# A change to a kernel

A Trainium2 kernel in raw Bass. Each change is traced through the code before it is run; then its result is given, and at the end why.

## The inputs

From the reference program:

~~~python
kernel_name = 'mk_hybrid_d1_jaxref_r4_ea9ce1'
~~~

The reference program's inputs, by name, type and shape:

~~~text
L0_attn_a_x: float32 [4, 1024, 512]
L0_attn_a_in_proj_w: float32 [2192, 512]
L0_attn_a_conv_w: float32 [1152, 4]
L0_attn_a_conv_b: float32 [1152]
L0_attn_a_dt_bias: float32 [16]
L0_attn_a_A_log: float32 [16]
L0_attn_a_D: float32 [16]
L0_attn_a_norm_w: float32 [1024]
L0_attn_a_out_proj_w: float32 [512, 1024]
L0_attn_b_in_proj_w: float32 [512, 2368]
L0_attn_b_conv_w: float32 [1280, 4]
L0_attn_b_conv_b: float32 [1280]
L0_attn_b_A_log: float32 [64]
L0_attn_b_D: float32 [64]
L0_attn_b_dt_bias: float32 [64]
L0_attn_b_norm_w: float32 [1024]
L0_attn_b_out_proj_w: float32 [1024, 512]
L0_ffn_in_gamma: float32 [512]
L0_ffn_in_beta: float32 [512]
L0_ffn_agg_w: float32 [512, 512]
L0_ffn_agg_b: float32 [512]
L0_ffn_pn_gamma: float32 [512]
L0_ffn_pn_beta: float32 [512]
L0_ffn_d1_w: float32 [512, 2048]
L0_ffn_d1_b: float32 [2048]
L0_ffn_d2_w: float32 [2048, 512]
L0_ffn_d2_b: float32 [512]
L0_ffn_bc_w: float32 [512, 512]
L0_ffn_bc_b: float32 [512]
L0_ffn_gate_w: float32 [512, 512]
L0_ffn_gate_b: float32 [512]
L0_ffn_out_gamma: float32 [512]
L0_ffn_out_beta: float32 [512]
~~~

## The kernel

This version passes the check below. Parts that the changes do not touch are left out, as marked.

~~~python
from contextlib import ExitStack
import concourse.bass as bass
from concourse import mybir
F32 = mybir.dt.float32
F32R = mybir.dt.float32r
BF16 = mybir.dt.bfloat16
ALU = mybir.AluOpType
ACT = mybir.ActivationFunctionType
P = 128
DM = 512
KD = DM // P
E = 1024
KE = E // P
BATCH, SEQ = 4, 1024
TOK = BATCH * SEQ
SUP = 256
NSUP = TOK // SUP
SUP_PER_BATCH = SEQ // SUP
# ... lines 19 to 23 left out
FREE = 2
EXP_LN_TABLE = "natural_log_exp_and_others"
STORED = 16
class Signals:
# ... lines 28 to 33 left out
    def clear(self, eng):
        for s in self.named.values():
            eng.sem_clear(s)
# ... lines 37 to 46 left out
class Mixer:
    def __init__(self, tag, heads, head_dim, state, eps, gate_scale, conv_scale, gate_first):
# ... lines 49 to 55 left out
        self.blocks = [(E + b * P, P) for b in range(KE + 2 * state // P)]
# ... lines 57 to 62 left out
def build_constants(nc, ctx, ffn):
# ... lines 64 to 90 left out
    with nc.Block() as block:
# ... lines 92 to 102 left out
        def _(pool):
# ... lines 104 to 132 left out
            c["steps"] = k[0]
        @block.vector
        def _(dve):
            dve.wait_ge(made, c["steps"])
# ... lines 137 to 148 left out
def mixer_phase(nc, sig, before, cfg, c, first_mixer, psum, x_src, x_dst, w):
    H, HP, N, NS = cfg.H, cfg.HP, cfg.N, cfg.slots
    NB = len(cfg.blocks)
    NSET, R, ND = cfg.sets, cfg.rows, cfg.copies
    FOLD = 2 * N == P
# ... lines 154 to 160 left out
    with ctx:
# ... lines 162 to 178 left out
        xnT = sb("xnT", [P, KD, SUP])
        pre = sb("pre", [P, NB, HALO + SUP])
        cv = sb("cv", [P, NB, SUP])
        xs = sb("xs", [P, KE, SUP])
        bcs = sb("bcs", [P, 2, SUP])
        z_raw = sb("z_raw", [P, KE, SUP])
        zs = sb("zs", [P, KE, SUP])
# ... lines 186 to 225 left out
        raw_ready = sig("raw_ready")
        nabs_ready = sig("nabs_ready")
        sp_ready = sig("sp_ready")
        tap_ready = sig("tap_ready")
        conv_done = sig("conv_done")
        halo_done = sig("halo_done")
        z_ready = sig("z_ready")
        silu_done = sig("silu_done")
        zs_done = sig("zs_done")
        xt_ready = sig("xt_ready")
        bt_ready = sig("bt_ready")
        aa_ready = sig("aa_ready")
        xdt_done = sig("xdt_done")
        cs3_ready = sig("cs3_ready")
        hilo_ready = sig("hilo_ready")
        gt_ready = sig("gt_ready")
        l_side_ready = sig("l_side_ready")
        rhs_ready = [sig("rhs0_ready"), sig("rhs1_ready")]
        lhs_ready = sig("lhs_ready")
        e3_ready = sig("e3_ready")
        kcol_ready = sig("kcol_ready")
        kept = sig("kept")
        folded = sig("folded")
        y1_ready = sig("y1_ready")
        skip_done = sig("skip_done")
        y1x_ready = sig("y1x_ready")
        xw_ready = sig("xw_ready")
        dec_done = sig("dec_done")
        state_ready = sig("state_ready")
        seg_full = sig("seg_full")
        exp_done = sig("exp_done")
        m_ready = sig("m_ready")
        ydiag_done = sig("ydiag_done")
        y1_added = sig("y1_added")
        yz_done = sig("yz_done")
        sq_done = sig("sq_done")
        rs_ready = sig("rs_ready")
        rv_ready = sig("rv_ready")
        r1_ready = sig("r1_ready")
        out_done = sig("out_done")
        def spread(names, slots):
            return [names[len(names) * s // slots:len(names) * (s + 1) // slots] for s in range(slots)]
        blocks = [f"blk{b}" for b in range(NB)]
        fill0, fill1 = spread(["dt"] + blocks, NS), spread(["z1", "z2"], NS)
        b_and_g = ["BG"] if FOLD else ["BT", "GT"]
# ... lines 271 to 278 stand in the diff
                steps += fill0[2 * p] if nxt else []
                steps += [f"seg0.{p + 1}"] if p + 1 < NP else []
                steps += fill0[2 * p + 1] if nxt else []
# ... lines 282 to 289 stand in the diff
                steps += fill1[2 * p + 1] if nxt else []
                if p + 1 == NP:
                    steps += (["small0"] if nxt else []) + state_steps(1)
                if p == 0:
                    steps += ["ident1"]
                steps += [f"ydiag1.{2 * p}", f"ydiag1.{2 * p + 1}"]
            return steps
        def unit_bank(p, k):
# ... lines 298 to 308 stand in the diff
        assert len(loop_uses) % 2 == 0
        assert first_uses[-2:] == loop_uses[-2:] == (["small0"] + state_steps(1))[-2:]
        class Section:
            def __init__(self, uses, base, parity, i, n, ln, before):
                self.uses, self.base, self.parity = uses, base, parity
                self.i, self.n, self.ln, self.before = i, n, ln, before
            def full(self, name):
                return self.base + self.uses.index(name) + 1
            def bank(self, name):
                return work[(self.parity + self.uses.index(name)) % 2]
        FIRST = len(pro_steps)
        LOOP = FIRST + len(first_uses)
        LAST = LOOP + (NSUP - 2) * len(loop_uses)
        def prologue():
            return Section(pro_steps, 0, 0, None, 0, 1, None)
        def first():
            return Section(first_uses, FIRST, FIRST % 2, 0, 1, 2, (pro_steps[-2:], None, 0))
        def body(r):
            return Section(loop_uses, r * len(loop_uses) + LOOP, LOOP % 2, r + 1, r + 2, r + 3,
                           (loop_uses[-2:], r, r + 1))
        def last_but_one():
            sec = body(NSUP - 3)
            sec.ln = None
            return sec
        def last():
            return Section(last_uses, LAST, LOOP % 2, NSUP - 1, None, None, (loop_uses[-2:], NSUP - 2, NSUP - 1))
        def epilogue():
            return Section(epi_steps, LAST + len(last_uses), (LOOP + len(last_uses)) % 2, NSUP, None, None,
                           (last_uses[-2:], NSUP - 1, None))
        def freed(eng, name, i, n):
            if name[:3] == "xnT":
                eng.wait_ge(xnT_ready, FREE + n * 2 + int(name[3]) + 1)
            elif name == "dt":
# ... lines 342 to 351 stand in the diff
                eng.wait_ge(bt_ready, FREE + i + 1)
            elif name == "BG":
                eng.wait_ge(bt_ready, FREE + i + 1)
                eng.wait_ge(gt_ready, i + 1)
            elif name == "sums":
                eng.wait_ge(cs3_ready, n + 1)
            elif name == "GT":
                eng.wait_ge(gt_ready, i + 1)
            elif name == "small0":
                eng.wait_ge(hilo_ready, FREE + n * 2 + 1)
            elif name == "small1":
                eng.wait_ge(hilo_ready, FREE + i * 2 + 2)
            elif name[:4] == "yoff":
                eng.wait_ge(y1_ready, FREE + i * 4 + 2 * int(name[4]) + "ab".index(name[5]) + 1)
            elif name[:5] == "state":
                eng.wait_ge(state_ready, FREE + i * 4 + 2 * int(name[5]) + (2 if FOLD else "ab".index(name[6]) + 1))
            elif name in ("rs0", "prs"):
                eng.wait_ge(rs_ready, FREE + i * 2 + (name == "rs0"))
            elif name in ("rt0", "prt"):
                eng.wait_ge(rv_ready, FREE + i * 2 + (name == "rt0"))
            elif name in ("out0", "pout"):
                eng.wait_ge(out_done, FREE + i * 2 + (name == "out0"))
            else:
                raise ValueError(name)
        with nc.Block() as block:
            @block.sync
            def _(sp):
                for s in stored:
                    sp.sem_inc(s, STORED)
                sp.dma_start(x_in[:], xs_src[0]).then_inc(x_loaded, 16)
                w_cols = w["in_proj"].rearrange("(t p) n -> p t n", p=P)
                sp.dma_start(w_in[:, :, E:], w_cols[:, :, E:]).then_inc(xbc_loaded, 16)
                sp.dma_start(w_in[:, :, 0:E], w_cols[:, :, 0:E]).then_inc(z_loaded, 16)
                sp.dma_start(w_out[:], w["out_proj"].rearrange("(k p) n -> p k n", p=P)).then_inc(out_loaded, 16)
                if first_mixer:
                    for b in range(4):
                        for q in range(4):
                            sp.dma_start(c["masks"][32 * q:32 * q + 32, b], c["masked_bf"][32 * b:32 * b + 32]
                                         ).then_inc(c["masks_loaded"], 16)
                def load_x(m):
                    sp.wait_ge(xn_ready, FREE + 2 * m)
                    sp.dma_start(x_in[:], xs_src[m]).then_inc(x_loaded, 16)
                def load_res(i, j):
                    sp.wait_ge(stored[j], STORED + 16 * i)
# ... lines 396 to 399 left out
                def step(i, m, prev, nxt):
                    if m is not None:
                        load_x(m)
                    if prev is not None:
                        store(prev, 1)
                    load_res(i, 1)
                    store(i, 0)
                    if nxt is not None:
                        load_res(nxt, 0)
                load_x(1)
                load_res(0, 0)
                before.clear(sp)
                step(0, 2, None, 1)
                with sp.Fori(0, NSUP - 3) as r:
                    step(r + 1, r + 3, r, r + 2)
                step(NSUP - 2, None, NSUP - 3, NSUP - 1)
                step(NSUP - 1, None, NSUP - 2, None)
                store(NSUP - 1, 1)
                for s in stored:
                    sp.wait_ge(s, STORED + 16 * NSUP)
            @block.tensor
            def _(pe):
                def project(dst, col, m):
                    for k in range(KD):
                        mm = nc.tensor.matmul(dst, w_in[:, k, col:col + m], xnT[:, k, :],
                                              start=(k == 0), stop=(k == KD - 1))
                    return mm
                def b_times_c(bank):
                    for j in range(2):
                        mm = nc.tensor.matmul(bank[:, GCOL + j * P:GCOL + (j + 1) * P], bcs[0:N, 0, j * P:(j + 1) * P],
                                              bcs[0:N, 1, j * P:(j + 1) * P], start=True, stop=True)
                    return mm
                def use(name, sec):
                    i, n = sec.i, sec.n
                    idx = sec.uses.index(name)
                    if idx >= 2:
                        freed(pe, sec.uses[idx - 2], i, n)
                    elif sec.before:
                        names, bi, bn = sec.before
                        freed(pe, names[idx], bi, bn)
                    bank = sec.bank(name)
                    if name[:3] == "xnT":
                        j = int(name[3])
                        pe.wait_ge(xn_ready, FREE + 2 * n + j + 1)
                        for k in range(KD):
                            mm = nc.tensor.transpose(bank[:, k * P:(k + 1) * P], xn[:, j, k * P:(k + 1) * P], ident[:])
                    elif name == "dt":
                        pe.wait_ge(xnT_ready, FREE + 2 * n + 2)
                        for j in range(2):
                            for k in range(KD):
                                mm = nc.tensor.matmul(bank[:, j * H:(j + 1) * H], xnT[:, k, j * P:(j + 1) * P],
                                                      w_in[:, k, cfg.dt_col:cfg.dt_col + H],
                                                      start=(k == 0), stop=(k == KD - 1))
                    elif name[:3] == "blk":
# ... lines 454 to 462 stand in the diff
                        for q in range(4):
                            mm = nc.tensor.transpose(bank[:, q * P:(q + 1) * P],
                                                     xs[:, half * 4 + q, j * P:(j + 1) * P], ident[:])
                    elif name in ("BT", "BG"):
                        pe.wait_ge(silu_done, FREE + 2 * i + 2)
                        for j in range(2):
                            mm = nc.tensor.matmul(bank[:, j * N:(j + 1) * N], bcs[0:N, 0, j * P:(j + 1) * P],
                                                  ident[0:N, 0:N], start=True, stop=True)
                        if name == "BG":
                            mm = b_times_c(bank)
                    elif name == "sums":
                        pe.wait_ge(aa_ready, n + 1)
                        for k, tri in enumerate((tri_le, tri_gt, ones)):
                            mm = nc.tensor.matmul(bank[:, k * 2 * H:(k + 1) * 2 * H], tri[:],
                                                  aa[:, 0, :, :, 0, :].rearrange("p j g e -> p (j g) e"),
                                                  start=True, stop=True)
                    elif name == "GT":
                        pe.wait_ge(silu_done, FREE + 2 * i + 2)
                        mm = b_times_c(bank)
                    elif name[:5] == "small":
                        j = int(name[5])
                        if j == 0:
                            pe.wait_ge(aa_ready, n + 1)
                        for k in range(NSET):
                            for d in range(ND):
                                mm = nc.tensor.matmul(bank[d * P // ND:(d + 1) * P // ND, k * P:(k + 1) * P],
                                                      aa[:, d, j, 4 * k:min(NS, 4 * k + 4)].rearrange(
                                                          "p g a e -> p (g a e)"), tri_le[:], start=True, stop=True)
                    elif name[:4] == "yoff":
                        j, q = int(name[4]), "ab".index(name[5])
                        pe.wait_ge(state_ready, FREE + 2 * (2 * i + j))
                        if FOLD:
                            c_half = bcs[N:P, 0, j * P:(j + 1) * P] if q else bcs[0:N, 1, j * P:(j + 1) * P]
                            mm = nc.tensor.matmul(bank[:, :], c_half, state[q * N:(q + 1) * N, :], start=True, stop=True)
                        else:
                            mm = nc.tensor.matmul(bank[:, :], bcs[0:N, 1, j * P:(j + 1) * P],
                                                  state[0:N, q * 512:(q + 1) * 512], start=True, stop=True)
                    elif name[:5] == "state":
                        j = int(name[5])
                        pe.wait_ge(xw_ready, FREE + 2 * i + j + 1)
                        if FOLD:
                            for q in range(2):
                                mm = nc.tensor.matmul(bank[q * N:(q + 1) * N, :], bt[:, j, :],
                                                      xw[:, q * 512:(q + 1) * 512], start=True, stop=True)
                        else:
                            q = "ab".index(name[6])
                            mm = nc.tensor.matmul(bank[0:N, :], bt[:, j, :], xw[:, q * 512:(q + 1) * 512],
                                                  start=True, stop=True)
                    elif name in ("rs0", "prs"):
                        pe.wait_ge(sq_done, FREE + 2 * (2 * i + (name == "rs0")))
                        for b in range(KE):
                            q = b % 4
                            mm = nc.tensor.matmul(bank[32 * q:32 * q + 32, 0:P], ones[:, 0:32], sq[:, b, :],
                                                  start=(b < 4), stop=(b >= 4))
                    elif name in ("rt0", "prt"):
                        pe.wait_ge(rs_ready, FREE + 2 * i + (name == "rt0"))
                        mm = nc.tensor.matmul(bank[:, 0:1], rs[:], c["quad_row"][:], start=True, stop=True)
                    else:
                        pe.wait_ge(yz_done, FREE + 2 * (2 * i + (name == "out0")))
                        for k in range(KE):
                            mm = nc.tensor.matmul(bank[:, :], yz[:, k, :], w_out[:, k, :],
                                                  start=(k == 0), stop=(k == KE - 1))
                    mm.then_inc(work_full, 1)
                def seg_unit(tile, p):
# ... lines 527 to 529 left out
                    for k in range(4):
                        slot, half, r = unit_bank(p, k)
                        nc.tensor.matmul(seg[k // 2][:, (k % 2) * 512:(k % 2 + 1) * 512], c["lhs"][r:r + 32, p // 2, :],
                                         c["rhs"][p // 2][r:r + 32, 4 * half:4 * half + 4, :].rearrange("p h l -> p (h l)"),
# ... lines 534 to 540 left out
                                                  start=False, stop=True, skip_group_check=True)
                            if b == 0 and k % 2 == 1:
                                mm.then_inc(seg_full, 1)
                def ydiag_slot(tile, j, s):
                    pe.wait_ge(m_ready, FREE + tile * NS + s + 1)
                    if PADDED:
                        for e in range(2):
                            slot, odd, _ = unit_bank(s // 2, 2 * (s % 2) + e)
                            for q in range(4):
                                mm = nc.tensor.matmul(ybank[32 * q:32 * q + 32, slot * P:(slot + 1) * P],
                                                      xdt[:, j, 4 * slot + q, 16 * odd:16 * odd + 32],
                                                      decay[:, slot_buffer(j, s), 4 * e + q, :],
                                                      start=False, stop=True, skip_group_check=True)
                    else:
                        for b in range(4):
                            for q in range(2):
                                mm = nc.tensor.matmul(ybank[64 * q:64 * q + 64, (4 * s + b) * P:(4 * s + b + 1) * P],
                                                      xdt[:, j, 8 * s + 2 * b + q, :],
                                                      decay[:, slot_buffer(j, s), 4 * q + b, :],
                                                      start=False, stop=True, skip_group_check=True)
                    mm.then_inc(ydiag_done, 1)
                def ident_add(tile):
                    pe.wait_ge(y1x_ready, FREE + tile + 1)
                    pe.wait_ge(yz_done, FREE + 2 * tile)
                    if not cfg.gate_first:
                        pe.wait_ge(sq_done, FREE + 2 * tile)
                    for b in range(KE):
                        mm = nc.tensor.matmul(ybank[:, b * P:(b + 1) * P], y1[:, b * P:(b + 1) * P], ident[:],
                                              start=(b % 4 == 0), stop=False, is_transpose=True,
                                              skip_group_check=True)
                    mm.then_inc(y1_added, 1)
                def run(sec, steps):
                    for name in steps:
                        if is_use(name):
                            use(name, sec)
                        elif name[:5] == "ident":
                            ident_add(2 * sec.i + int(name[5]))
                        else:
                            kind, s = name.split(".")
                            j = int(kind[-1])
                            if kind[:3] == "seg":
                                seg_unit(2 * sec.i + j, int(s))
                            else:
                                if s == "0":
                                    pe.wait_ge(xdt_done, FREE + 2 * sec.i + j + 1)
# ... lines 586 to 594 stand in the diff
                with pe.Fori(0, NSUP - 3) as r:
                    run(body(r), schedule(True, True))
                run(last_but_one(), schedule(True, True))
                run(last(), schedule(True, False))
                run(epilogue(), epi_steps)
            @block.scalar
            def _(act):
                steps = Steps()
                def link(ins):
                    ins.then_inc(a_chain, 1)
                    act.wait_ge(a_chain, steps.next())
                def xnT_copy(sec, j):
                    act.wait_ge(work_full, sec.full(f"xnT{j}"))
                    nc.scalar.copy(xnT[:, :, j * P:(j + 1) * P],
                                   sec.bank(f"xnT{j}")[:, :].rearrange("p (k t) -> p k t", k=KD)
                                   ).then_inc(xnT_ready, 1)
                def softplus(sec):
                    act.wait_ge(nabs_ready, sec.n + 1)
                    link(nc.scalar.activation(sp_e[:], sp_e[:], ACT.Exp))
                    nc.scalar.activation(sp_e[:], sp_e[:], ACT.Ln, bias=1.0).then_inc(sp_ready, 1)
                def block_copy(sec, b):
                    m = cfg.blocks[b][1]
                    act.wait_ge(work_full, sec.full(f"blk{b}"))
                    if b == 0:
                        act.wait_ge(halo_done, FREE + sec.n)
                    bank = sec.bank(f"blk{b}")
                    nc.scalar.copy(pre[0:m, b, HALO:], bank[0:m, 0:SUP])
# ... lines 622 to 631 stand in the diff
                    act.wait_ge(xt_ready, FREE + 4 * n)
                    nc.scalar.activation(xs[:], cv[:, 0:KE, :], ACT.Silu).then_inc(silu_done, 1)
                    act.wait_ge(y1_ready, FREE + 4 * n)
                    if FOLD:
                        nc.scalar.activation(bcs[:, 0, :], cv[:, KE, :], ACT.Silu)
                        nc.scalar.activation(bcs[0:N, 1, :], cv[N:P, KE, :], ACT.Silu).then_inc(silu_done, 1)
                    else:
# ... lines 639 to 644 stand in the diff
                def xt_copy(sec, k):
                    j, half = divmod(k, 2)
                    act.wait_ge(work_full, sec.full(f"xT{k}"))
                    if k == 0:
                        act.wait_ge(skip_done, FREE + 2 * sec.i)
                        act.wait_ge(xdt_done, FREE + 2 * sec.i)
                    nc.scalar.copy(xt[:, j, half * 512:(half + 1) * 512], sec.bank(f"xT{k}")[:, :]
                                   ).then_inc(xt_ready, 1)
                def bt_copy(sec):
                    act.wait_ge(work_full, sec.full(b_and_g[0]))
                    act.wait_ge(state_ready, FREE + 4 * sec.i)
                    nc.scalar.copy(bt[:].rearrange("p j n -> p (j n)"), sec.bank(b_and_g[0])[:, 0:2 * N]
                                   ).then_inc(bt_ready, 1)
                def sums_exp(i):
                    act.wait_ge(cs3_ready, i + 1)
                    act.wait_ge(dec_done, FREE + 2 * i)
                    act.wait_ge(y1_ready, FREE + 4 * i)
                    nc.scalar.activation(e3[:], cs3[:], ACT.Exp).then_inc(e3_ready, 1)
                def slot_exp(sec, j, s):
                    tile = 2 * sec.i + j
                    act.wait_ge(seg_full, tile * NS + s + 1)
                    act.wait_ge(ydiag_done, FREE + 2 + tile * NS + s - 3)
                    nc.scalar.activation(decay[:, slot_buffer(j, s)].rearrange("p h l -> p (h l)"),
                                         seg[s % 2][:, :], ACT.Exp).then_inc(exp_done, 1)
                def square(tile):
                    for half in range(2):
                        cols = slice(half * 4, half * 4 + 4)
                        act.wait_ge(yz_done, FREE + 2 * tile + half + 1)
                        if half == 0:
                            act.wait_ge(rs_ready, FREE + tile)
                        src = yz[:, cols, :] if cfg.gate_first else \
                            ybank[:, half * 512:(half + 1) * 512].rearrange("p (b t) -> p b t", b=4)
                        nc.scalar.activation(sq[:, cols, :], src, ACT.Square).then_inc(sq_done, 1)
                def out_rsqrt(tile):
                    act.wait_ge(rv_ready, FREE + tile + 1)
                    act.wait_ge(out_done, FREE + tile)
                    link(nc.scalar.activation(rr[:], rv[:], ACT.Ln))
                    nc.scalar.activation(rr[:], rr[:], ACT.Exp, scale=-0.5).then_inc(r1_ready, 1)
                def fills(sec, names):
                    for name in names:
                        if name == "dt":
                            softplus(sec)
                        elif name[0] == "z":
                            z_copy(sec, name)
                        else:
# ... lines 690 to 708 stand in the diff
                            fills(sec, fill0[2 * p])
                        if p + 1 < NP:
                            slot_exp(sec, 0, 2 * p + 2)
                            slot_exp(sec, 0, 2 * p + 3)
                        if nxt:
# ... lines 714 to 721 stand in the diff
                        if nxt:
                            fills(sec, fill1[2 * p])
                        if p + 1 < NP:
                            slot_exp(sec, 1, 2 * p + 2)
                            slot_exp(sec, 1, 2 * p + 3)
                        if nxt:
                            fills(sec, fill1[2 * p + 1])
                    if nxt:
                        sums_exp(sec.n)
                        silus(sec)
                for s in (xnT_ready, tap_ready, z_ready, silu_done, xt_ready, bt_ready, exp_done, sq_done, e3_ready):
                    act.sem_inc(s, FREE)
                with nc.allow_non_contiguous_dma(reason="small vectors"):
                    for dst, name in ((dt_bias, "dt_bias"), (a_log, "A_log"), (d_skip, "D")):
                        act.dma_start(dst[:], w[name].rearrange("(a h) -> a h", a=1).to_broadcast([P, H])
                                      ).then_inc(small_loaded, 16)
                    act.dma_start(conv_w[:], w["conv_w"].rearrange("(b p) t -> p b t", p=P)).then_inc(small_loaded, 16)
                    act.dma_start(conv_b[:], w["conv_b"].rearrange("(b p) -> p b", p=P)).then_inc(small_loaded, 16)
                    act.dma_start(norm_w[:], w["norm_w"].rearrange("(k p) -> p k", p=P)).then_inc(small_loaded, 16)
                nc.scalar.preload_act_table_set(EXP_LN_TABLE)
                sec = prologue()
                act.wait_ge(setup_v, 1)
                nc.scalar.activation(a_low[:], a_low[:], ACT.Exp)
                nc.scalar.activation(a_high[:], a_high[:], ACT.Exp).then_inc(setup_a, 1)
                act.wait_ge(conv_scaled, 1)
                xnT_copy(sec, 0)
                xnT_copy(sec, 1)
# ... lines 749 to 756 stand in the diff
                per = 3
                base = steps.section(0)
                with act.Fori(0, NSUP - 3) as r:
                    steps.section(r * per + base)
                    supertile(body(r), True, True)
                    assert steps.n == per, steps.n
                steps.section((NSUP - 3) * per + base)
                supertile(last_but_one(), True, True)
                supertile(last(), True, False)
                square(2 * NSUP - 1)
                out_rsqrt(2 * NSUP - 1)
            @block.vector
            def _(dve):
                steps = Steps()
                def link(ins):
                    ins.then_inc(v_chain, 1)
                    dve.wait_ge(v_chain, steps.next())
                def norm_stats(n):
                    dve.wait_ge(x_loaded, 16 * n + 16)
                    nc.vector.bn_stats(stats[:, 0, :], x_in[:, 0, :])
                    link(nc.vector.bn_stats(stats[:, 1, :], x_in[:, 1, :]))
                    nc.vector.memset(carrier[:], 0.0)
                    nc.vector.bn_aggr(mv[:, 0, :], stats[:, 0, :])
                    link(nc.vector.bn_aggr(mv[:, 1, :], stats[:, 1, :]))
                    nc.vector.tensor_scalar(ln_v[:], mv[:, :, 1], LN_EPS, None, ALU.add).then_inc(var_ready, 1)
                def norm_apply(n):
                    dve.wait_ge(r0_ready, n + 1)
                    dve.wait_ge(xnT_ready, FREE + 2 * n)
                    for j in range(2):
                        nc.vector.tensor_scalar(xn[:, j, :], x_in[:, j, :], mv[:, j, 0:1], ln_r[:, j:j + 1],
                                                ALU.subtract, ALU.mult).then_inc(xn_ready, 1)
                def dt_raw(sec):
                    dve.wait_ge(work_full, sec.full("dt"))
                    nc.vector.tensor_tensor(raw[:], sec.bank("dt")[:, 0:2 * H].rearrange("p (j h) -> p j h", j=2),
                                            dt_bias[:].unsqueeze(1).to_broadcast([P, 2, H]), ALU.add
                                            ).then_inc(raw_ready, 1)
                    dve.wait_ge(raw_ready, FREE + sec.n + 1)
                    nc.vector.scalar_tensor_tensor(out=sp_e[:], in0=raw[:], scalar=-1.0, in1=raw[:],
                                                   op0=ALU.mult, op1=ALU.min).then_inc(nabs_ready, 1)
                def dt_finish(sec):
                    dve.wait_ge(sp_ready, sec.n + 1)
                    link(nc.vector.scalar_tensor_tensor(out=dt[:], in0=raw[:], scalar=0.0, in1=sp_e[:],
                                                        op0=ALU.max, op1=ALU.add))
                    link(nc.vector.tensor_tensor(a_step[:], dt[:], a_low[:].unsqueeze(1).to_broadcast([P, 2, H]),
# ... lines 801 to 804 left out
                def conv_blocks(sec, group):
                    dve.wait_ge(tap_ready, FREE + sec.n * NB + group[-1] + 1)
                    for t in range(HALO):
                        for b in group:
                            m = cfg.blocks[b][1]
                            ins = nc.vector.scalar_tensor_tensor(
                                out=cv[0:m, b, :], in0=pre[0:m, b, t:t + SUP], scalar=conv_w[0:m, b, t:t + 1],
# ... lines 812 to 814 left out
                            else:
                                ins.then_inc(v_chain, 1)
                                taps_count = steps.next()
                        if t < HALO - 1:
                            dve.wait_ge(v_chain, taps_count)
                def halo(sec):
# ... lines 821 to 823 left out
                    nc.vector.tensor_scalar(pre[:, :, 0:HALO], pre[:, :, SUP:SUP + HALO], k, None, ALU.mult
# ... lines 825 to 858 left out
                def sums(sec):
                    dve.wait_ge(work_full, sec.full("sums"))
                    dve.wait_ge(e3_ready, FREE + sec.n)
                    nc.vector.tensor_copy(cs3[:].rearrange("p a j h -> p (a j h)"), sec.bank("sums")[:, 0:6 * H]
                                          ).then_inc(cs3_ready, 1)
                def masked_gt(sec):
                    dve.wait_ge(work_full, sec.full(b_and_g[-1]))
# ... lines 866 to 868 left out
                    nc.vector.tensor_tensor(gt[:], sec.bank(b_and_g[-1])[:, GCOL:GCOL + 2 * P].rearrange("p (j l) -> p j l", j=2),
                                            tri_le[:].unsqueeze(1).to_broadcast([P, 2, P]), ALU.mult
                                            ).then_inc(gt_ready, 1)
                def small_sums(sec, j):
                    dve.wait_ge(work_full, sec.full(f"small{j}"))
                    sums_of = sec.bank(f"small{j}")[0:R, 0:NSET * P]
# ... lines 875 to 891 left out
                def from_state(sec, j):
                    tile = 2 * sec.i + j
                    for q in range(2):
                        name = f"yoff{j}" + "ab"[q]
# ... lines 896 to 902 left out
                        nc.vector.tensor_tensor(y1[:, q * 512:(q + 1) * 512].rearrange("p (h q) -> p h q", h=hh),
                                                sec.bank(name)[:, :].rearrange("p (h q) -> p h q", h=hh),
# ... lines 905 to 914 left out
                def state_add(sec, j):
                    tile = 2 * sec.i + j
                    dve.wait_ge(dec_done, FREE + tile + 1)
                    if FOLD:
                        dve.wait_ge(work_full, sec.full(f"state{j}"))
                        nc.vector.tensor_tensor(state[:], state[:], sec.bank(f"state{j}")[:, :], ALU.add
                                                ).then_inc(state_ready, 2)
                        return
                    for q in range(2):
                        name = f"state{j}" + "ab"[q]
                        dve.wait_ge(work_full, sec.full(name))
                        half = state[0:N, q * 512:(q + 1) * 512]
                        nc.vector.tensor_tensor(half, half, sec.bank(name)[0:N, :], ALU.add
                                                ).then_inc(state_ready, 1)
                def gate(sec, j):
# ... lines 930 to 932 left out
                    for half in range(2):
                        dve.wait_ge(ydiag_done, FREE + 2 + tile * NS + (half + 1) * (NS // 2))
                        cols = slice(half * 4, half * 4 + 4)
                        nc.vector.tensor_tensor(yz[:, cols, :],
                                                ybank[:, half * 512:(half + 1) * 512].rearrange("p (b t) -> p b t", b=4),
                                                zs[:, cols, j * P:(j + 1) * P], ALU.mult).then_inc(yz_done, 1)
                def square_sums(sec, name):
                    dve.wait_ge(work_full, sec.full(name))
                    nc.vector.tensor_copy(rs[:], sec.bank(name)[:, 0:P]).then_inc(rs_ready, 1)
                def rms_var(sec, name):
                    dve.wait_ge(work_full, sec.full(name))
                    nc.vector.tensor_scalar(rv[:], sec.bank(name)[:, 0:1], 1.0 / E, cfg.eps, ALU.mult, ALU.add
# ... lines 945 to 948 left out
                def out_add(sec, name, i, j):
                    dve.wait_ge(res_loaded[j], 16 * i + 16)
                    dve.wait_ge(work_full, sec.full(name))
                    nc.vector.scalar_tensor_tensor(out=x_res[:, j, :], in0=sec.bank(name)[:, :], scalar=rr[:],
                                                   in1=x_res[:, j, :], op0=ALU.mult, op1=ALU.add
                                                   ).then_inc(out_done, 1)
                def supertile(sec, prev, nxt):
                    i = sec.i
                    masked_gt(sec)
                    if prev:
                        square_sums(sec, "prs")
                    from_state(sec, 0)
                    if prev:
                        rms_var(sec, "prt")
                    make_xdt(sec, 0)
                    slot_mult(sec, 0, 0)
                    if prev:
# ... lines 966 to 968 left out
                    if prev:
                        out_add(sec, "pout", i - 1, 1)
                    small_sums(sec, 1)
                    for p in range(NP):
                        for g in (2 * p, 2 * p + 1):
                            if nxt and "dt" in fill0[g]:
                                dt_raw(sec)
                                dt_finish(sec)
                            blks = [int(name[3:]) for name in fill0[g] if name != "dt"] if nxt else []
# ... lines 978 to 984 left out
                            elif g % 2 == 0:
# ... lines 986 to 989 left out
                    square_sums(sec, "rs0")
                    from_state(sec, 1)
                    rms_var(sec, "rt0")
# ... lines 993 to 995 left out
                    out_add(sec, "out0", i, 0)
                    if nxt:
# ... lines 998 to 1008 left out
                    if nxt:
                        sums(sec)
# ... lines 1011 to 1013 left out
                    if nxt:
# ... lines 1015 to 1018 left out
                sec = prologue()
# ... lines 1020 to 1045 left out
                sums(sec)
# ... lines 1047 to 1053 left out
                base = steps.section(0)
                per = 2 + 3 + 3 + 2 + 2 * NB + 4
                with dve.Fori(0, NSUP - 3) as r:
                    steps.section(r * per + base)
                    supertile(body(r), True, True)
                    assert steps.n == per, (steps.n, per)
                steps.section((NSUP - 3) * per + base)
# ... lines 1061 to 1063 left out
                square_sums(sec, "prs")
                rms_var(sec, "prt")
                out_scale(2 * NSUP - 1)
                out_add(sec, "pout", NSUP - 1, 1)
# ... lines 1068 to 1138 left out
def ffn_phase(nc, sig, before, tag, c, psum, x_src, x_dst, w):
# ... lines 1140 to 1145 left out
    GT = NT * P
# ... lines 1147 to 1158 left out
    with ctx:
# ... lines 1160 to 1218 left out
        with nc.Block() as block:
            @block.sync
            def _(sp):
                def load_x(n):
                    sp.dma_start(x_in[n % 2][:], src_t[n]).then_inc(x_loaded[n % 2], 16)
                def load_res(n):
                    if n >= 2:
                        sp.wait_ge(stored[n % 2], 16 * (n // 2))
                    elif n == 1:
# ... lines 1228 to 1254 left out
            def _(pe):
# ... lines 1256 to 1274 left out
                def beside(step, place):
                    if 1 <= step < AHEAD:
                        for t in TILES.get(place, ()):
                            prepare(step, t)
                    for _ in range(PRODUCTS[step][PLACES.index(place)]):
# ... lines 1280 to 1367 left out
            def _(act):
# ... lines 1369 to 1378 left out
                def x1T_copy(n, t):
# ... lines 1380 to 1382 left out
                    nc.scalar.copy(x1T[n][:, :, t * P:(t + 1) * P], work[t % 2][:, :].rearrange("p (k q) -> p k q", k=KD)
# ... lines 1384 to 1390 left out
                def keep_logits(step, places):
                    first = sum(map(sum, PRODUCTS[:step])) + sum(PRODUCTS[step][:PLACES.index(places[0])])
                    past = first + sum(PRODUCTS[step][PLACES.index(x)] for x in places)
# ... lines 1394 to 1438 left out
            def _(dve):
# ... lines 1440 to 1446 left out
                def over_b(vec, blocks=KD):
                    return vec[:].unsqueeze(2).to_broadcast([P, blocks, BATCH])
# ... lines 1449 to 1624 left out
def build(nc, out, **a):
# ... lines 1626 to 1634 left out
    with ExitStack() as ctx:
# ... lines 1636 to 1643 left out
        for k, stage in enumerate(STAGES):
# ... lines 1645 to 1647 left out
            elif stage == "B":
# ... lines 1649 to 1671 left out
~~~

## The check

Each version is built for the chip and then run in the instruction-level simulator with its race detector on. The run must end, and the outputs must be finite and agree with the reference within bounds. A version can fail by a data race, a semaphore race, a deadlock, NaN or inf, wrong values, a read of memory that it has not written, or a refusal by the build. The simulator fills memory that was never written with NaN and refuses most reads of bytes that still belong to an earlier tile.

## Change 1, to the kernel above

~~~diff
--- before.py
+++ after.py
@@ -271,8 +271,9 @@
         def state_steps(j):
             return [f"state{j}"] if FOLD else [f"state{j}a", f"state{j}b"]
         def head(prev, nxt):
-            return (["zz"] + (["xnT0", "xnT1"] if nxt else []) + ["xT0", "xT1", "xT2", "xT3"] + b_and_g + ["seg0.0"]
-                    + (["prs"] if prev else []) + ["yoff0a", "yoff0b"] + (["prt", "pout"] if prev else []) + ["small1"])
+            return (["zza", "xT0", "xT1", "xT2", "xT3"] + b_and_g + ["seg0.0", "zzb"]
+                    + (["prs"] if prev else []) + ["yoff0a", "yoff0b"] + (["prt"] if prev else [])
+                    + (["xnT0", "xnT1"] if nxt else []) + (["pout"] if prev else []) + ["small1"])
         def schedule(prev, nxt):
             steps = head(prev, nxt)
             for p in range(NP):
@@ -282,8 +283,8 @@
                 if p == 0:
                     steps += ["ident0"]
                 steps += [f"ydiag0.{2 * p}", f"ydiag0.{2 * p + 1}"]
-            steps += (["z0"] if nxt else []) + state_steps(0)
-            steps += ["seg1.0", "rs0", "yoff1a", "yoff1b", "rt0", "out0"]
+            steps += (["z0a"] if nxt else []) + state_steps(0)
+            steps += ["seg1.0"] + (["z0b"] if nxt else []) + ["rs0", "yoff1a", "yoff1b", "rt0", "out0"]
             for p in range(NP):
                 steps += fill1[2 * p] if nxt else []
                 steps += [f"seg1.{p + 1}"] if p + 1 < NP else (["sums"] if nxt else [])
@@ -298,11 +299,13 @@
             if ND > 1:
                 return k // 2, k % 2, 32 * (2 * (k % 2) + k // 2)
             return 4 * (p // 2) + k, p % 2, 32 * k
+        Z_ORDER = ["z0a", "z0b", "z1", "z2", "zza", "zzb"]
+        Z_BLOCKS = {"z0a": (0,), "z0b": (1,), "z1": (2, 3), "z2": (4, 5), "zza": (6,), "zzb": (7,)}
         def slot_buffer(j, s):
             return (j * NS + s) % DECAYS
         def is_use(step):
             return not step.startswith(("seg", "ydiag", "ident"))
-        pro_steps = ["xnT0", "xnT1", "dt"] + blocks + ["z0", "z1", "z2", "sums", "small0"]
+        pro_steps = ["xnT0", "xnT1", "dt"] + blocks + ["z0a", "z0b", "z1", "z2", "sums", "small0"]
         epi_steps = ["prs", "prt", "pout"]
         first_uses, loop_uses, last_uses = ([s for s in schedule(*a) if is_use(s)]
                                             for a in ((False, True), (True, True), (True, False)))
@@ -342,10 +345,10 @@
                 eng.wait_ge(raw_ready, FREE + n + 1)
             elif name[:3] == "blk":
                 eng.wait_ge(tap_ready, FREE + n * NB + int(name[3:]) + 1)
-            elif name == "zz":
-                eng.wait_ge(z_ready, FREE + i * 4 + 4)
+            elif name[:2] == "zz":
+                eng.wait_ge(z_ready, FREE + i * 6 + 5 + "ab".index(name[2]))
             elif name[0] == "z":
-                eng.wait_ge(z_ready, FREE + n * 4 + int(name[1]) + 1)
+                eng.wait_ge(z_ready, FREE + n * 6 + Z_ORDER.index(name) + 1)
             elif name[:2] == "xT":
                 eng.wait_ge(xt_ready, FREE + i * 4 + int(name[2]) + 1)
             elif name == "BT":
@@ -454,9 +457,8 @@
                         col, m = cfg.blocks[int(name[3:])]
                         mm = project(bank[0:m, 0:SUP], col, m)
                     elif name[0] == "z":
-                        k = 3 if name == "zz" else int(name[1])
-                        for half in range(2):
-                            mm = project(bank[:, half * SUP:(half + 1) * SUP], (2 * k + half) * P, P)
+                        for place, b in enumerate(Z_BLOCKS[name]):
+                            mm = project(bank[:, place * SUP:(place + 1) * SUP], b * P, P)
                     elif name[:2] == "xT":
                         j, half = divmod(int(name[2]), 2)
                         pe.wait_ge(silu_done, FREE + 2 * i + 1)
@@ -586,9 +588,9 @@
                                 ydiag_slot(2 * sec.i + j, j, int(s))
                 pe.sem_inc(ydiag_done, FREE + 2)
                 pe.wait_ge(xbc_loaded, 16)
-                run(prologue(), pro_steps[:-5])
+                run(prologue(), pro_steps[:-6])
                 pe.wait_ge(z_loaded, 16)
-                run(prologue(), pro_steps[-5:])
+                run(prologue(), pro_steps[-6:])
                 pe.wait_ge(w_out_ready, 1)
                 pe.wait_ge(c["masks_loaded"], 16 * 16)
                 run(first(), schedule(False, True))
@@ -622,10 +624,11 @@
                     nc.scalar.activation(cv[0:m, b, :], bank[0:m, 0:SUP], ACT.Identity, bias=conv_b[0:m, b:b + 1],
                                          scale=conv_w[0:m, b, TAPS - 1:TAPS]).then_inc(tap_ready, 1)
                 def z_copy(sec, name):
-                    k = 3 if name == "zz" else int(name[1])
+                    got = Z_BLOCKS[name]
                     act.wait_ge(work_full, sec.full(name))
-                    nc.scalar.copy(z_raw[:, 2 * k:2 * k + 2, :],
-                                   sec.bank(name)[:, :].rearrange("p (b t) -> p b t", b=2)).then_inc(z_ready, 1)
+                    nc.scalar.copy(z_raw[:, got[0]:got[-1] + 1, :],
+                                   sec.bank(name)[:, 0:len(got) * SUP].rearrange("p (b t) -> p b t", t=SUP)
+                                   ).then_inc(z_ready, 1)
                 def silus(sec):
                     n = sec.n
                     act.wait_ge(conv_done, FREE + (n + 1) * NB)
@@ -639,6 +642,7 @@
                         nc.scalar.activation(bcs[:], cv[:, KE:NB, :], ACT.Silu).then_inc(silu_done, 1)
                 def gate_silu(i):
                     act.wait_ge(yz_done, FREE + 4 * i)
+                    act.wait_ge(z_ready, FREE + 6 * i + 6)
                     nc.scalar.activation(zs[:], z_raw[:], ACT.Silu, scale=cfg.gate_scale
                                          ).then_inc(zs_done, 1)
                     nc.scalar.preload_act_table_set(EXP_LN_TABLE)
@@ -690,19 +694,20 @@
                             block_copy(sec, int(name[3:]))
                 def supertile(sec, prev, nxt):
                     i = sec.i
-                    z_copy(sec, "zz")
-                    if nxt:
-                        xnT_copy(sec, 0)
-                        xnT_copy(sec, 1)
+                    z_copy(sec, "zza")
                     for k in range(4):
                         xt_copy(sec, k)
                     bt_copy(sec)
                     if prev:
                         square(2 * i - 1)
+                    z_copy(sec, "zzb")
                     gate_silu(i)
                     slot_exp(sec, 0, 0)
                     if prev:
                         out_rsqrt(2 * i - 1)
+                    if nxt:
+                        xnT_copy(sec, 0)
+                        xnT_copy(sec, 1)
                     slot_exp(sec, 0, 1)
                     for p in range(NP):
                         if nxt:
@@ -714,8 +719,10 @@
                             fills(sec, fill0[2 * p + 1])
                     square(2 * i)
                     if nxt:
-                        z_copy(sec, "z0")
+                        z_copy(sec, "z0a")
                     slot_exp(sec, 1, 0)
+                    if nxt:
+                        z_copy(sec, "z0b")
                     slot_exp(sec, 1, 1)
                     out_rsqrt(2 * i)
                     for p in range(NP):
@@ -749,8 +756,8 @@
                 softplus(sec)
                 for b in range(NB):
                     block_copy(sec, b)
-                for k in range(3):
-                    z_copy(sec, f"z{k}")
+                for name in Z_ORDER[:4]:
+                    z_copy(sec, name)
                 sums_exp(0)
                 silus(sec)
                 supertile(first(), False, True)
~~~

### Trace

**Step 1. The hunks in order.**
1. `head`: `zz` becomes `zza` (first) and `zzb` (after `seg0.0`). `xnT0/xnT1` move after `prt`.
2. `schedule`: `z0` becomes `z0a` before state 0 and `z0b` after `seg1.0`.
3. `Z_ORDER`, `Z_BLOCKS` are new; `pro_steps` grows by one.
4. `freed`: `z_ready` is counted by 6 per supertile.
5. PE z projection walks `Z_BLOCKS`; work banks and `xnT` are touched.
6. PE prologue split moves from -5 to -6.
7. `z_copy`: writes `z_raw[:, got[0]:got[-1]+1]` from a bank prefix.
8. `gate_silu`: adds a wait on `z_ready`.
9. ACT `supertile` head: same reordering, `xnT_copy` after `out_rsqrt`.
10. ACT middle: `z0a`, `slot_exp(1,0)`, `z0b`, `slot_exp(1,1)`.
11. ACT prologue copies `Z_ORDER[:4]`.

**Step 2. Use counts and bank parity.** The loop gains `zzb` and `z0b`, two uses, so `assert len(loop_uses) % 2 == 0` holds as before. The tail is unchanged, so `first_uses[-2:] == loop_uses[-2:]` holds. `pro_steps` grows by one, and `first()` takes `FIRST % 2`, so the prologue's alternation continues. `LOOP` and `LAST` come from lengths, and `full` and `bank` come from `index`. Every name is unique in its section. The last six prologue steps are `z0a z0b z1 z2 sums small0`; the slice at -6 therefore puts `pe.wait_ge(z_loaded, 16)` in front of the first z projection.

**Step 3. Do `z_ready` values match the increments?** ACT adds FREE, then 4 in the prologue. At i=0, `zza` is count 5 and `zzb` count 6, matching `FREE + i*6 + 5 + "ab".index(name[2])`. For n=1, `z0a`, `z0b`, `z1`, `z2` are 7, 8, 9, 10, matching `n*6 + Z_ORDER.index(name) + 1`. At i=7, `zza` is 47 and `zzb` 48. At i=15, they are 95 and 96, and nothing follows with `nxt` false. The z increments all come from ACT copies, whose queue is strict FIFO by the Trainium skill's PSUM page, so no stray increment can meet a wait.

**Step 4. Are blocks and shapes right?** Old `z0`, `z1`, `z2`, `zz` covered blocks 0-1, 2-3, 4-5, 6-7; the new table covers the same eight once. `z0a` projects into `bank[:, 0:256]`, and the copy reads `sec.bank(name)[:, 0:256]` as `(b t)` with t=256, b=1, into `z_raw[:, 0:1, :]`. `z1` gives 512 columns and b=2. No unwritten column is read. The single projection accumulates over k=0..3 with `start` at k=0, all inside one 2 KiB bank.

**Step 5. `gate_silu` reads `z_raw` soon after `zzb` writes it on the same engine. Is that ordered?** Issue order alone would not be enough. The added `act.wait_ge(z_ready, FREE + 6 * i + 6)` requires the `zzb` copy's own increment, and every earlier z copy. At i=0 it is FREE+6, available right then. It cannot block, since the copy stands before it.

**Step 6. Can `z0a` overwrite `z_raw` while `gate_silu` reads it?** `square(2 * i)` precedes `z_copy(sec, "z0a")` and waits for `yz_done`, which gate 0 raises after its `ydiag` work. The gate multiplies by `zs`; its wait on `zs_done` would be in left-out lines 930 to 932. Those lines are untouched. `z0b` comes later still.

**Step 7. `xnT` is single-buffered; does the move clobber it?** `zza` and `zzb` of supertile i read `xnT` for i. `xnT_copy` writes only after `work_full` reaches the `xnT0` transpose, which PE issues after `zzb`. The skill's tensor engine page says matmuls complete in program order, so the count proves `zzb` finished reading. `dt` needs `xnT_ready >= FREE+2n+2`, and blocks, `z0a` and `z0b` follow it on PE. All therefore see the new `xnT`.

**Step 8. PE head, middle trip, FOLD.** The uses are `zza` 0, `xT0..3` 1-4, `BG` 5, `zzb` 6, `prs` 7, `yoff0a` 8, `yoff0b` 9, `prt` 10, `xnT0` 11, `xnT1` 12, `pout` 13, `small1` 14.
- `zzb` waits for `xT3`'s copy, earlier on ACT.
- `prs` waits for `BG`: `bt_ready` and `gt_ready`, the first work on DVE.
- `yoff0a` waits for `zzb`'s copy. ACT reaches it after `square(2i-1)`, which needs `yz_done` from the previous supertile.
- `xnT0` waits for `y1_ready`, and `xnT1` waits for `prt`'s `rv_ready`.
- `pout` waits for `xnT0`'s copy. ACT gets there after `slot_exp(0,0)` (`seg0.0` is issued) and `out_rsqrt(2i-1)` (needs `rv_ready`, from `prt`).
- `small1` waits for `xnT1`'s copy.

DVE runs `masked_gt`, `prs`, `from_state`, `prt`, `make_xdt`, `slot_mult(0,0)`, then `out_add pout`. None of its visible waits before `pout` needs `xnT`. No cycle appears.

**Step 9. Non-FOLD and edge trips.** With `BT`, `GT`, `zzb` waits for `bt_ready`, and `prs` waits for `gt_ready`. In the first section there is no `prs`: FOLD `yoff0b` waits for `zzb`; `xnT0` waits for `yoff0a`; `small1` waits for `xnT0`. In the last section `pout` waits for `yoff0b` and `small1` for `prt`. Section starts use `sec.before`: `zza` and `xT0` inherit the two previous tail uses with their bi and bn.

**Step 10. Is `xn` for n=i+1 ready, and can `norm_apply` now block?** Before the change `xnT0` preceded `xT0` and `BG` on PE, and DVE begins a supertile with `masked_gt`, which waits for `BG` or `GT`. So `norm_apply(i+1)` must already stand before that. `norm_apply(i+2)` waits for `xnT_ready` of both i+1 copies. Its call is in left-out lines; the DVE lines 966 to 968 are the only hidden ones between `slot_mult(0,0)` and `out_add`. They are likely not the place for it. After `small_sums(sec, 1)` the copies are already implied.

**Step 11. Middle of the supertile.** PE: `z0a`, state 0, `seg1.0`, `z0b`, `rs0`, `yoff1a`.
FOLD: `z0b` waits for `z0a`'s copy, `rs0` for `state0`, `yoff1a` for `z0b`'s copy. Non-FOLD: `z0b` waits for `state0a`, `rs0` for `state0b`.
Is `state_add(sec, 0)` ahead of `square_sums(sec, "rs0")` on DVE? `yoff1a` already needs `state_ready >= FREE+4i+2`, and `from_state(sec, 1)` directly follows `square_sums` in print. The add must therefore precede both.
ACT copies `z0b` after `slot_exp(1,0)`, which needs `seg1.0` and old `ydiag` counts. Both come before `z0b` on PE. A cycle would need DVE to do slot (1,1) before state 0, as in the hidden lines 978 to 989; the printed j=0 order puts slot work after `from_state`.

**Step 12. Bank collisions.** Each use still waits for the reader of the use two back, so PE never enters a bank still being read. Neighbouring uses alternate banks. ACT's link count of 3 is untouched, since no `link` moved in or out.

**Step 13. Weighing.** No fault was found. The riskiest access is the `gate_silu` read of `z_raw[:, 7]` just after `zzb` writes it, closed by `act.wait_ge(z_ready, FREE + 6 * i + 6)`. The remaining risk is a deadlock through left-out DVE or pool waits. The forecast is a pass.

Verdict before the run: it passes the check (chance of passing: 88 in 100).

### Result

The version passed the check. It also gave the right result on a Trainium2 chip.

## Why change 1 passed

A near version failed with a data race:

~~~text
RaceCondition: Single-core race (core 0)
READ(a_z_raw) without proper synchronization with prior op WRITE(a_z_raw) which is Activation instruction #59, but this READ is only synchronized with Activation instructions through #57.
Prior Instruction I-1747 : ACT TensorCopy wait:S[m_work_full]>=27 out=[dt.float32@a_z_raw_set+1792:[[2048, 128], [1, 256]]] in=[dt.float32@work0_set:[[512, 128], [1, 256]]]  update:S[m_z_ready]++1
Current Instruction I-1749 : ACT Activation wait:S[m_yz_done]>=2 out=[dt.float32@a_zs_set:[[2048, 128], [1, 2048]]] in=[dt.float32@a_z_raw_set:[[2048, 128], [1, 2048]], 0, 1, 0] func=ActivationFunctionType.Silu  update:S[m_zs_done]++1
~~~

From that version to this one:

~~~diff
--- before.py
+++ after.py
@@ -272,6 +272,7 @@
             return [f"state{j}"] if FOLD else [f"state{j}a", f"state{j}b"]
         def head(prev, nxt):
-            return (["zza"] + (["xnT0", "xnT1"] if nxt else []) + ["xT0", "xT1", "xT2", "xT3"] + b_and_g + ["seg0.0", "zzb"]
-                    + (["prs"] if prev else []) + ["yoff0a", "yoff0b"] + (["prt", "pout"] if prev else []) + ["small1"])
+            return (["zza", "xT0", "xT1", "xT2", "xT3"] + b_and_g + ["seg0.0", "zzb"]
+                    + (["prs"] if prev else []) + ["yoff0a", "yoff0b"] + (["prt"] if prev else [])
+                    + (["xnT0", "xnT1"] if nxt else []) + (["pout"] if prev else []) + ["small1"])
         def schedule(prev, nxt):
             steps = head(prev, nxt)
@@ -642,4 +643,5 @@
                 def gate_silu(i):
                     act.wait_ge(yz_done, FREE + 4 * i)
+                    act.wait_ge(z_ready, FREE + 6 * i + 6)
                     nc.scalar.activation(zs[:], z_raw[:], ACT.Silu, scale=cfg.gate_scale
                                          ).then_inc(zs_done, 1)
@@ -694,7 +696,4 @@
                     i = sec.i
                     z_copy(sec, "zza")
-                    if nxt:
-                        xnT_copy(sec, 0)
-                        xnT_copy(sec, 1)
                     for k in range(4):
                         xt_copy(sec, k)
@@ -707,4 +706,7 @@
                     if prev:
                         out_rsqrt(2 * i - 1)
+                    if nxt:
+                        xnT_copy(sec, 0)
+                        xnT_copy(sec, 1)
                     slot_exp(sec, 0, 1)
                     for p in range(NP):
~~~

The weakest place is the ACT pair `z_copy(sec, "zzb")` then `gate_silu(i)`. The copy writes block 7 of `z_raw`, and the Silu reads all eight blocks next. The added `act.wait_ge(z_ready, FREE + 6 * i + 6)` orders them: FREE + 6 at i=0 needs the `zzb` copy's own increment.

The near version lacks that wait. Its message names the pair: the write at offset 1792 = 7 × 256, and the Silu read waiting only for `m_yz_done` >= 2. Its `work_full` >= 27 fits `zzb` in the first FOLD section: 18 prologue uses with NB = 9, then the ninth use.

Before change 1, the `zz` copy was covered indirectly. PE waited for its `z_ready` before a use two places later, and ACT waited for that use's `work_full` before reaching the gate.

The rule comes from the message and code: the copy's completion must be waited for, as issue order on one engine does not order the read.

A second fault of the near version, not shown by its run, follows from the code: its `head` puts `xnT0`, `xnT1` before `zzb`, so where `nxt` is true `zzb` would project the next supertile's `xnT`. The new order of `head` and the moved `xnT_copy` calls prevent that.

The trace in hindsight. Step 5 decided it: it names the same-engine read after write and the added wait. Step 7 also closes the `xnT` overwrite, the near version's second fault.
Step 5 has false words, "available right then" and "It cannot block": the wait holds ACT until the `zzb` copy completes, which is its purpose; it only cannot deadlock. The counts 7 to 10, 47, 48, 95, 96 and the use indices 0 to 14 recount correctly.
Step 6 rested partly on left-out lines 930 to 932. Step 10 guessed at lines 966 to 968, and step 11 at 978 to 989. Step 10's closing words, that the copies are already implied after `small_sums(sec, 1)`, are false for the first section: there `small1` waits only for the copy of `xnT0`, as step 9 says, so the copy of `xnT1` is not implied. The pass settles their deadlock doubts for this test in the simulator, and the reported chip run also ended with the right result.

To carry over. When a reordering puts a producer directly before its consumer on ScalarE, check whether a wait on the producer's own increment remains, because the earlier order may have supplied it through another engine. When a projection is split around a refill of its single-buffered input, check that every part still comes before the refill.
